# A change to a kernel

A Trainium2 kernel in raw Bass. Each change is traced through the code before it is run; then its result is given, and at the end why.

## The inputs

From the reference program:

~~~python
kernel_name = 'mk_adj_ffn_d2_adj_r2_3fa361'
~~~

The reference program's inputs, by name, type and shape:

~~~text
x: float32 [4096, 128]
adj: int32 [4096, 4096]
L0_gnn_inlayer2: float32 [4096, 128]
L0_gnn_W: float32 [128, 128]
L0_gnn_b: float32 [128]
L0_gnn_w1: float32 [128]
L0_gnn_b1: float32 [1]
L0_gnn_w2: float32 [128]
L0_gnn_b2: float32 [1]
L0_ffn_sW1: float32 [128, 128]
L0_ffn_sb1: float32 [128]
L0_ffn_sW2: float32 [128, 128]
L0_ffn_sb2: float32 [128]
L0_ffn_sW3: float32 [128, 128]
L0_ffn_sb3: float32 [128]
L0_ffn_eW1: float32 [4, 128, 128]
L0_ffn_eb1: float32 [4, 128]
L0_ffn_eW2: float32 [4, 128, 64]
L0_ffn_eb2: float32 [4, 64]
L0_ffn_eW3: float32 [4, 64, 128]
L0_ffn_eb3: float32 [4, 128]
L0_ffn_gW: float32 [128, 4]
L0_ffn_gb: float32 [4]
L1_gnn_Wq: float32 [128, 128]
L1_gnn_Wk: float32 [128, 128]
L1_gnn_Wv: float32 [128, 128]
L1_gnn_weightr: float32 [128, 128]
L1_gnn_weightd: float32 [128, 128]
L1_gnn_bias: float32 [128]
L1_ffn_hl_w: float32 [4, 32, 128]
L1_ffn_hl_b: float32 [4, 32]
L1_ffn_wq: float32 [4, 4, 32, 32]
L1_ffn_wk: float32 [4, 32, 32]
L1_ffn_wv: float32 [4, 32, 32]
L1_ffn_gate_w: float32 [4, 4, 128]
L1_ffn_gate_b: float32 [4, 4]
L1_ffn_ln_g: float32 [32]
L1_ffn_ln_b: float32 [32]
L1_ffn_fc1_w: float32 [32, 32]
L1_ffn_fc1_b: float32 [32]
L1_ffn_fc2_w: float32 [32, 32]
L1_ffn_fc2_b: float32 [32]
L1_ffn_fnorm_g: float32 [32]
L1_ffn_fnorm_b: float32 [32]
L1_ffn_fgate_w: float32 [4, 128]
~~~

## The kernel

This version passes the check below. Parts that the changes do not touch are left out, as marked.

~~~python
from contextlib import ExitStack
import concourse.bass as bass
from concourse import mybir
ALU = mybir.AluOpType
ACT = mybir.ActivationFunctionType
AX = mybir.AxisListType
F32 = mybir.dt.float32
BF16 = mybir.dt.bfloat16
F16 = mybir.dt.float16
I32 = mybir.dt.int32
P = 128
N = 4096
D = 128
NT = N // P
CT = 4
CW = CT * P
# ... lines 17 to 24 left out
S_HIDDEN, E_HIDDEN, N_EXP = 128, 64, 4
class Count:
    def __init__(self, sem, per=0, credit=0):
        self.sem, self.per, self.credit = sem, per, credit
# ... lines 29 to 31 left out
    def __init__(self, eng, sem, turn=0, per=0):
        self.eng, self.sem, self.base, self.k, self.per = eng, sem, turn * per, 0, per
# ... lines 34 to 68 left out
def stage_layernorm(k, tag, Y, YT=None, load=None):
    nc = k.nc
    EPS = 1e-5
    with ExitStack() as ctx:
        bn = k.sb(ctx, f"{tag}_bn", [P, NT, 6], F32)
        st = k.sb(ctx, f"{tag}_st", [P, 5, NT], F32)
        pt = k.ps(ctx, f"{tag}_pt", [P, 2, CW])
# ... lines 76 to 79 left out
        with nc.Block() as block:
# ... lines 81 to 107 left out
            def _(act):
                act.wait_ge(var_in, 1)
                nc.scalar.activation(std, var, ACT.Sqrt).then_inc(std_out, 1)
                if YT is not None:
                    for c in range(NC):
                        act.wait_ge(turned, c + 1)
                        nc.scalar.activation(YT[:, c * CW:(c + 1) * CW], pt[:, c % 2], ACT.Copy).then_inc(moved, 1)
            if YT is not None:
                @block.tensor
                def _(pe):
                    for c in range(NC):
# ... lines 119 to 121 left out
                        for t in range(CT):
                            mm = nc.tensor.matmul(pt[:, c % 2, t * P:(t + 1) * P], Y[:, c * CT + t, :],
# ... lines 124 to 136 left out
        pF = k.ps(ctx, "gat_pF", [P, 2, CW])
        pS = k.ps(ctx, "gat_pS", [P, D + 1])
        loaded, steps, prod = k.sem("gatv_loaded"), k.sem("gatv_steps"), k.sem("gatv_A_done")
        f_done, rows, moved, summed = k.sem("gatv_f"), k.sem("gatv_rows"), k.sem("gatv_moved"), k.sem("gatv_sum")
        sv_done, filled = k.sem("gatv_sv"), k.sem("gatv_filled")
        def load(sp):
            sp.dma_start(W[:], a["W"]).then_inc(loaded, 16)
            for i, v in enumerate((a["w1"], a["w2"], a["b"])):
                sp.dma_start(cols[:, i:i + 1], v.rearrange("(p o) -> p o", o=1)).then_inc(loaded, 16)
            for i, v in enumerate((a["b1"], a["b2"])):
                sp.dma_start(cols[:, 3 + i:4 + i], v.rearrange("(o p) -> o p", o=1).broadcast_to([P, 1])).then_inc(loaded, 16)
            sp.dma_start(in2[:], a["inlayer2"].rearrange("(t p) f -> p t f", p=P)).then_inc(loaded, 16)
        stage_layernorm(k, "ln0", g.V[:, :, 0:D], load=load)
        with nc.Block() as block:
            @block.gpsimd
            def _(pool):
                pool.memset(g.row0[:], 0.0).then_inc(filled, 1)
                pool.wait_ge(filled, 1)
                pool.memset(g.row0[0:1, :], 1.0).then_inc(filled, 1)
                pool.memset(g.V[:, :, D:D + 1], 1.0).then_inc(filled, 1)
            @block.tensor
            def _(pe):
                pe.wait_ge(loaded, 16 * 7)
                for i in range(2):
                    w = cols[:, i:i + 1].broadcast_to([P, P])
                    nc.tensor.matmul(pA[:, i], w, W[:], start=(i == 0), stop=True, skip_group_check=True)
                for i in range(2):
                    w = cols[:, i:i + 1].broadcast_to([P, P])
                    mm = nc.tensor.matmul(pk[:, i:i + 1], w, cols[:, 2:3], start=(i == 0), stop=True, skip_group_check=True)
                mm.then_inc(prod, 1)
                pe.wait_ge(filled, 3)
                for t in range(NT):
                    mm = nc.tensor.matmul(pS[:], k.ones[:], g.V[:, t, :], start=(t == 0), stop=(t == NT - 1))
                mm.then_inc(summed, 1)
                for i in range(2):
                    pe.wait_ge(f_done, i + 1)
                    for c in range(NC):
                        n = i * NC + c
                        if n >= 2:
                            pe.wait_ge(moved, n - 1)
                        for t in range(CT):
                            f = g.fcol[:, i, c * CT + t:c * CT + t + 1].broadcast_to([P, P])
                            mm = nc.tensor.matmul(pF[:, n % 2, t * P:(t + 1) * P], f, k.ident[:],
                                                  start=(t == 0), stop=True, skip_group_check=True)
                        mm.then_inc(rows, 1)
            @block.scalar
            def _(act):
                for i, dst in enumerate((g.f1row, g.f2row)):
                    for c in range(NC):
                        n = i * NC + c
                        act.wait_ge(rows, n + 1)
                        nc.scalar.activation(dst[:, c * CW:(c + 1) * CW], pF[:, n % 2], ACT.Copy).then_inc(moved, 1)
            @block.vector
            def _(dve):
                ch = Chain(dve, steps)
                dve.wait_ge(prod, 1)
                ch.link(dve.tensor_copy(Ab[:], pA[:]))
                ch.link(dve.tensor_tensor(kap[:], pk[:], cols[:, 3:5], ALU.add))
                dve.wait_ge(loaded, 16 * 7)
                for i in range(2):
                    w = Ab[:, i:i + 1, :].broadcast_to([P, NT, D])
                    ch.link(dve.tensor_tensor(sq[:], in2[:], w, ALU.mult))
                    ch.link(dve.tensor_reduce(g.fcol[:, i], sq[:], AX.X, ALU.add))
                    dve.tensor_scalar(g.fcol[:, i], g.fcol[:, i], kap[:, i:i + 1], None, ALU.add).then_inc(f_done, 1)
                dve.wait_ge(f_done, 2)
                ch.link(dve.tensor_scalar(g.f2s[:, 0], g.fcol[:, 1], SLOPE, None, ALU.mult))
                ch.link(dve.tensor_scalar(g.f2s[:, 1], g.fcol[:, 1], 1 - SLOPE, None, ALU.mult))
                dve.wait_ge(summed, 1)
                dve.tensor_copy(g.sumV[:], pS[:]).then_inc(sv_done, 1)
def stage_gat(k, g, adj):
    nc = k.nc
    QW = N // 4
    QN = 4 * CT
    AS = 4
# ... lines 211 to 217 stand in the diff
        NM = k.sb(ctx, "gat_nm", [P, 2, CT, N], BF16)
        L = k.sb(ctx, "gat_logits", [P, LS, CW], F32)
        Pr = k.sb(ctx, "gat_probs", [P, PSL, CW], F32)
        f1c = k.sb(ctx, "gat_f1c", [P, 2, CW], F32)
        mx = k.sb(ctx, "gat_mx", [P, CT, 4], F32)
        m4 = k.sb(ctx, "gat_m4", [P, 4, CT], F32)
        ecol = k.sb(ctx, "gat_ecol", [P, CT], F32)
        erow = k.sb(ctx, "gat_erow", [1, 2, CW], F32)
        Mrow = k.sb(ctx, "gat_Mrow", [P, 2, CW], BF16)
        rd = k.sb(ctx, "gat_rd", [P, CT], F32)
        pm = k.ps(ctx, "gat_pm", [P, 2, QW])
        pt = k.ps(ctx, "gat_pt", [P, TS, CW])
        po = k.ps(ctx, "gat_po", [P, CT, 2 * P])
        adj_in = [k.sem(f"gat_adj_in{s}") for s in range(AS)]
        converted = Count(k.sem("gat_converted"), QN, AS)
        biased = Count(k.sem("gat_biased"), RING)
        reduced = Count(k.sem("gat_reduced"), RING, 2)
        mcol = Count(k.sem("gat_mcol"), 1)
        steps = k.sem("gat_steps")
        rsteps = k.sem("gat_rsteps")
        f1_here = Count(k.sem("gat_f1_here"), 1)
        masked = Count(k.sem("gat_masked"), NT)
        logits = Count(k.sem("gat_logits_done"), NT)
        summed = Count(k.sem("gat_added"), NT, TS)
        probs = Count(k.sem("gat_probs_done"), NT, LS)
        used = Count(k.sem("gat_probs_used"), NT, PSL)
        out_done = Count(k.sem("gat_out"), 1)
        out_moved = Count(k.sem("gat_out_moved"), CT, CT)
        def chunk_plan(prepare):
            plan = []
            for j in range(NT):
# ... lines 249 to 255 stand in the diff
            return [p[1:] for p in sorted(plan, key=lambda p: p[0])]
        with nc.Block() as block:
            @block.sync
            def _(sp):
                with sp.Fori(0, NC) as c:
                    for q in range(QN):
                        t, w, s = q // 4, q % 4, q % AS
                        sp.wait_ge(converted.sem, converted.after(c, q + 1 - AS))
                        sp.dma_start(A[:, s], adj[bass.ds((c * CT + t) * P, P), w * QW:(w + 1) * QW]).then_inc(adj_in[s], 16)
            @block.vector
            def _(dve):
                dve.sem_inc(converted.sem, AS)
                dve.sem_inc(reduced.sem, 2)
                dve.sem_inc(summed.sem, TS)
                dve.sem_inc(out_moved.sem, CT)
                def convert(c, q, par):
                    t, w, s = q // 4, q % 4, q % AS
                    dve.wait_ge(adj_in[s], 16 * (c * (QN // AS) + (q // AS + 1)))
                    dve.tensor_scalar(NM[:, par, t, w * QW:(w + 1) * QW], A[:, s], 0.0, None, ALU.is_le).then_inc(converted.sem, 1)
                def piece(c, q):
                    dve.wait_ge(biased.sem, biased.after(c, q + 1))
                    dve.tensor_reduce(mx[:, q // 4, q % 4:q % 4 + 1], pm[:, q % 2], AX.X, ALU.max).then_inc(reduced.sem, 1)
                    if q < QN - 1:
                        return
                    ch = Chain(dve, steps, c, 6)
                    dve.wait_ge(reduced.sem, reduced.after(c, QN))
                    F, z, M, Mn = (m4[:, i] for i in range(4))
                    ch.link(dve.tensor_reduce(F, mx[:], AX.X, ALU.max))
                    ch.link(dve.tensor_scalar(ecol[:], F, -BIG / 2, None, ALU.is_lt))
                    ch.link(dve.tensor_scalar(F, F, FLOOR, None, ALU.max))
                    ch.link(dve.tensor_tensor(z, F, g.fcol[:, 0, bass.ds(c * CT, CT)], ALU.add))
                    ch.link(dve.tensor_scalar(M, z, SLOPE, None, ALU.mult))
                    ch.link(dve.tensor_tensor(M, M, z, ALU.max))
                    dve.scalar_tensor_tensor(out=Mn, in0=g.fcol[:, 0, bass.ds(c * CT, CT)], scalar=SLOPE, in1=M,
                                             op0=ALU.mult, op1=ALU.subtract).then_inc(mcol.sem, 1)
                def row(c, i, par):
                    s = (QN + i) % 2
                    dve.wait_ge(biased.sem, biased.after(c, QN + i + 1))
                    if i == 0:
                        dve.tensor_copy(Mrow[:, par], pm[:, s, 0:CW]).then_inc(reduced.sem, 1)
                        return
                    dve.tensor_copy(erow[:, par], pm[0:1, s, 0:CW]).then_inc(reduced.sem, 1)
                    dve.tensor_scalar(k.lone[:, bass.ds(c * CT, CT)], ecol[:], 1.0, None, ALU.mult).then_inc(rsteps, 1)
                    dve.tensor_scalar(f1c[:, par:par + 1], g.f1row[:, bass.ds(c * CW, CW)].unsqueeze(1), 1.0, None,
                                      ALU.mult).then_inc(f1_here.sem, 1)
                def chunk(c, par, prepare):
                    for what, i in chunk_plan(prepare):
                        if what == "mask":
                            s = i % TS
                            dve.wait_ge(masked.sem, masked.after(c, i + 1))
                            dve.wait_ge(logits.sem, logits.after(c, i + 1))
                            dve.tensor_tensor(L[:, i % LS], pt[:, s], L[:, i % LS], ALU.add).then_inc(summed.sem, 1)
                        elif what == "convert":
                            convert(c + 1, i, 1 - par)
                        elif what == "piece":
                            piece(c + 1, i)
                        elif what == "row":
                            row(c + 1, i, 1 - par)
                        elif what == "finish":
                            dve.wait_ge(out_done.sem, out_done.after(c, 1))
                            dve.reciprocal(rd[:], po[:, :, D]).then_inc(rsteps, 1)
                            dve.wait_ge(rsteps, 2 * c + (3 if prepare else 2))
                            for t in range(CT):
                                xt = k.X[:, bass.ds(c * CT + t, 1), :]
                                dve.scalar_tensor_tensor(out=xt, in0=po[:, t:t + 1, 0:D], scalar=rd[:, t:t + 1], in1=xt,
                                                         op0=ALU.mult, op1=ALU.add).then_inc(out_moved.sem, 1)
                for q in range(QN + 1):
                    if q < QN:
                        convert(0, q, 0)
                    if q >= 1:
                        piece(0, q - 1)
                for i in range(2):
                    row(0, i, 0)
                with dve.Fori(0, NC // 2 - 1) as m:
# ... lines 330 to 335 left out
            def _(act):
                act.sem_inc(probs.sem, LS)
                def chunk(c, par):
                    def logit(j):
                        act.wait_ge(probs.sem, probs.after(c, j + 1 - LS))
# ... lines 341 to 345 left out
                    for j in range(NT):
# ... lines 347 to 349 left out
                        act.wait_ge(used.sem, used.after(c, j + 1 - PSL))
                        nc.scalar.activation(Pr[:, j % PSL], L[:, j % LS], ACT.Exp,
                                             bias=g.f2s[:, 0, j:j + 1]).then_inc(probs.sem, 1)
# ... lines 353 to 357 left out
            def _(pe):
                pe.sem_inc(used.sem, PSL)
# ... lines 360 to 382 left out
                def mask(c, j, par):
                    pe.wait_ge(summed.sem, summed.after(c, j + 1 - TS))
                    if j == 0:
                        pe.wait_ge(reduced.sem, reduced.after(c, RING))
                    nc.tensor.matmul(pt[:, j % TS], g.row0[:], Mrow[:, par], start=True, stop=False, skip_group_check=True)
                    for t in range(CT):
                        mm = nc.tensor.matmul(pt[:, j % TS, t * P:(t + 1) * P], NM[:, par, t, j * P:(j + 1) * P], k.negbig[:],
                                              start=False, stop=(t == CT - 1), skip_group_check=True)
                    mm.then_inc(masked.sem, 1)
                def values(c, i):
                    pe.wait_ge(probs.sem, probs.after(c, i + 1))
                    if i == 0:
                        pe.wait_ge(out_moved.sem, out_moved.after(c, 0))
                    for t in range(CT):
                        mm = nc.tensor.matmul(po[:, t, 0:D + 1], Pr[:, i % PSL, t * P:(t + 1) * P], g.V[:, i, :],
# ... lines 398 to 466 left out
def stage_moe(k, a, Y, YT):
    nc = k.nc
    U = 1 + N_EXP
    with ExitStack() as ctx:
        W1 = k.sb(ctx, "moe_W1", [P, U, P], F32)
        W2 = k.sb(ctx, "moe_W2", [P, U, P], F32)
        W3 = k.sb(ctx, "moe_W3", [P, U, P], F32)
        b1 = k.sb(ctx, "moe_b1", [P, U], F32)
        b2 = k.sb(ctx, "moe_b2", [P, U], F32)
# ... lines 476 to 490 left out
        h1 = Count(k.sem("moe_h1"), U, 2)
        r1 = Count(k.sem("moe_r1"), U, 2)
        h2 = Count(k.sem("moe_h2"), U, 2)
        r2 = Count(k.sem("moe_r2"), U, 2)
        h3 = Count(k.sem("moe_h3"), U, 2)
        added = Count(k.sem("moe_added"), U, 2)
# ... lines 497 to 504 left out
        def load(sp):
            sp.dma_start(W1[:, 0], a["sW1"]).then_inc(loaded, 16)
            sp.dma_start(W1[:, 1:U], a["eW1"].rearrange("e i o -> i e o")).then_inc(loaded, 16)
            sp.dma_start(W2[:, 0], a["sW2"]).then_inc(loaded, 16)
            sp.dma_start(W2[:, 1:U, 0:E_HIDDEN], a["eW2"].rearrange("e i o -> i e o")).then_inc(loaded, 16)
            sp.dma_start(W3[:, 0], a["sW3"]).then_inc(loaded, 16)
            sp.dma_start(W3[0:E_HIDDEN, 1:U], a["eW3"].rearrange("e i o -> i e o")).then_inc(loaded, 16)
            sp.dma_start(W3[E_HIDDEN:E_HIDDEN + 1, 1:U], a["eb3"].rearrange("(a e) o -> a e o", a=1)).then_inc(loaded, 16)
            sp.dma_start(b1[:, 0:1], a["sb1"].rearrange("(p o) -> p o", o=1)).then_inc(loaded, 16)
            sp.dma_start(b1[:, 1:U], a["eb1T"]).then_inc(loaded, 16)
            sp.dma_start(b2[:, 0:1], a["sb2"].rearrange("(p o) -> p o", o=1)).then_inc(loaded, 16)
            sp.dma_start(b2[0:E_HIDDEN, 1:U], a["eb2T"]).then_inc(loaded, 16)
# ... lines 517 to 524 left out
        with nc.Block() as block:
# ... lines 526 to 529 left out
            def _(pe):
# ... lines 531 to 539 left out
                with pe.Fori(0, NC) as c:
# ... lines 541 to 557 left out
                    for u in range(U):
                        if u + 1 < U:
# ... lines 560 to 563 left out
                    third(U - 1)
            @block.scalar
            def _(act):
                act.wait_ge(exp_in, 1)
                nc.scalar.activation(G[:], G[:], ACT.Exp).then_inc(exp_out, 1)
                act.wait_ge(w_in, 1)
                nc.scalar.activation(sm[:, 3], sm[:, 3], ACT.Exp).then_inc(w_out, 1)
# ... lines 571 to 574 left out
                with act.Fori(0, NC) as c:
# ... lines 576 to 585 left out
                    for u in range(U):
                        if u + 1 < U:
# ... lines 588 to 590 left out
            def _(dve):
# ... lines 592 to 617 left out
                with dve.Fori(0, NC) as c:
                    ch = Chain(dve, steps2, c, 1 + CT * U)
                    ch.link(dve.tensor_scalar(cc[:], coef[:, bass.ds(c * CT, CT), :], 1.0, None, ALU.mult))
                    for u in range(U):
# ... lines 622 to 634 left out
def stage_graph_attention(k, a):
    nc = k.nc
    H, DH = G_HEADS, G_DH
# ... lines 638 to 640 left out
    PSL = 4
    LAG = 3
    U = H * NT
    KB = DH + 32
    with ExitStack() as outer:
# ... lines 646 to 654 left out
        with ExitStack() as ctx:
# ... lines 656 to 683 left out
            with nc.Block() as block:
# ... lines 685 to 715 left out
                @block.scalar
                def _(act):
                    for n, (h, s, c) in enumerate(units):
                        cols = slice(c * CW, (c + 1) * CW)
                        act.wait_ge(projected, n + 1)
                        if s == 0:
                            nc.scalar.activation(qA[:, h, cols], pp[:, n % 2], ACT.Copy, scale=DH ** -0.5).then_inc(his, 2)
                        else:
                            nc.scalar.activation(kA[:, h, cols], pp[:, n % 2], ACT.Copy).then_inc(his, 1)
                            nc.scalar.activation(kB[0:DH, h, cols], pp[0:DH, n % 2], ACT.Copy).then_inc(his, 1)
                    for c in range(NC):
                        act.wait_ge(vals, c + 1)
                        nc.scalar.activation(V[:, c * CT:(c + 1) * CT, :, DH:2 * DH], pv[:, c % 2], ACT.Copy).then_inc(vhigh, 1)
                @block.vector
                def _(dve):
                    for n, (h, s, c) in enumerate(units):
                        cols = slice(c * CW, (c + 1) * CW)
                        dve.wait_ge(his, 2 * (n + 1))
                        if s == 0:
                            dve.scalar_tensor_tensor(out=qB[0:DH, h, cols], in0=pp[0:DH, n % 2], scalar=DH ** -0.5,
                                                     in1=qA[0:DH, h, cols], op0=ALU.mult, op1=ALU.subtract).then_inc(los, 1)
                        else:
                            dve.tensor_tensor(kA[DH:P, h, cols], pp[DH:P, n % 2], kA[DH:P, h, cols],
                                              ALU.subtract).then_inc(los, 1)
                    for c in range(NC):
                        tiles = slice(c * CT, (c + 1) * CT)
                        dve.wait_ge(vhigh, c + 1)
                        dve.tensor_tensor(V[:, tiles, :, 0:DH], pv[:, c % 2], V[:, tiles, :, DH:2 * DH], ALU.subtract).then_inc(vmoved, 1)
                    dve.wait_ge(vsum, 1)
                    dve.tensor_copy(sums[:], ps[:]).then_inc(vsum_ok, 1)
                    dve.wait_ge(vsum_ok, 1)
                    dve.tensor_copy(sumV[:], sums[:, :, DH:2 * DH + 1]).then_inc(vsum_ok, 1)
                    dve.wait_ge(vsum_ok, 2)
                    dve.tensor_tensor(sumV[:, :, 0:DH], sumV[:, :, 0:DH], sums[:, :, 0:DH], ALU.add).then_inc(vsum_ok, 1)
        with ExitStack() as ctx:
            A = k.sb(ctx, "ga_adj", [P, AS, QW], I32)
            NM = k.sb(ctx, "ga_nm", [P, 2, CT, N], BF16)
            Pr = k.sb(ctx, "ga_probs", [P, PSL, CW], F32)
            Ph = k.sb(ctx, "ga_probs_hi", [P, PSL, CW], F16)
            Pl = k.sb(ctx, "ga_probs_lo", [P, PSL, CW], F16)
            mx = k.sb(ctx, "ga_mx", [P, H, CT, 4], F32)
            mc = k.sb(ctx, "ga_mc", [P, H, CT], F32)
            ms = k.sb(ctx, "ga_ms", [P, H, CT, 2], F16)
            ident16 = k.sb(ctx, "ga_ident16", [P, P], F16)
            uA = k.sb(ctx, "ga_uA", [P, CW], F32)
            uB = k.sb(ctx, "ga_uB", [DH + 1, CW], F32)
            lone = k.sb(ctx, "ga_lone", [1, CW], F32)
            rd = k.sb(ctx, "ga_rd", [P, CT], F32)
            Z = k.sb(ctx, "ga_Z", [P, 2, CT, D], F32)
            pm = k.ps(ctx, "ga_pm", [P, 2, QW])
            pt = k.ps(ctx, "ga_pt", [P, 2, CW])
            poA = k.ps(ctx, "ga_poA", [P, CW])
            poB = k.ps(ctx, "ga_poB", [DH + 1, CW])
            def pieces(h):
                return [("max", h, q) for q in range(QN)]
            def outputs(at, h):
                return [(at, ("output", h, 0))]
            def ring_with_next():
                uses = [("row", 1, 0)] + pieces(0) + pieces(1)[:2] + [("row", 0, 0)] + pieces(1)[2:]
                uses.insert(len(uses) // 2 + 4, ("output", 0, 0))
                return uses + [("output", 1, 0)]
            RING = len(ring_with_next())
            AHEAD = RING - 3
            assert RING % 2 == 0
            ahead = pieces(0) + pieces(1)[:2] + [("row", 0, 0)] + pieces(1)[2:]
            last_ring = [("row", 1, 0), ("output", 0, 0), ("output", 1, 0)]
            def chunk_plan(ring):
                plan = []
                for u in range(U):
                    plan += [(u, "scores", u), (u + LAG + 0.2, "values", u)]
                for h in range(H):
                    end = (h + 1) * NT - 1 + LAG
                    plan += [(end + 0.25, "lone", h), (end + 0.3, "sums_out", h)]
                step = (U + 1.0) / RING
                full = len(ring) == RING
# ... lines 791 to 796 stand in the diff
                    at += 0.01
                for q in range(QN if full else 0):
                    plan.append(((q + 0.1) * step, "convert", q))
                return [p[1:] for p in sorted(plan, key=lambda p: p[0])]
            def slot(i):
                return (AHEAD + i) % 2
            adj_in = [k.sem(f"ga_adj_in{s}") for s in range(AS)]
            converted = Count(k.sem("ga_converted"), QN, AS)
            scored = Count(k.sem("ga_scored"), RING, AHEAD)
            reduced = Count(k.sem("ga_reduced"), RING, 2 + AHEAD)
            mcol = Count(k.sem("ga_mcol"), 4 * H, 4 * H)
            trans = Count(k.sem("ga_trans"), U)
            probs = Count(k.sem("ga_probs_done"), U, 2)
            highs = Count(k.sem("ga_highs"), U, 2)
            lows = Count(k.sem("ga_lows"), U)
            used = Count(k.sem("ga_probs_used"), U, PSL)
            out_done = Count(k.sem("ga_out"), H, 1)
            moved_a = Count(k.sem("ga_moved_a"), H, 1)
            moved_b = Count(k.sem("ga_moved_b"), H, 1)
            steps = k.sem("ga_steps")
            made = k.sem("ga_made")
            with nc.Block() as block:
                @block.sync
                def _(sp):
                    with sp.Fori(0, NC) as c:
                        for q in range(QN):
                            t, w, s = q // 4, q % 4, q % AS
                            sp.wait_ge(converted.sem, converted.after(c, q + 1 - AS))
                            sp.dma_start(A[:, s], a["adj"][bass.ds((c * CT + t) * P, P), w * QW:(w + 1) * QW]).then_inc(adj_in[s], 16)
                @block.gpsimd
                def _(pool):
                    pool.memset(ident16[:], 0.0).then_inc(made, 1)
                    pool.wait_ge(made, 1)
                    pool.affine_select(out=ident16[:], in_=ident16[:], compare_op=ALU.not_equal, fill=1.0, base=0,
                                       pattern=[[-1, P]], channel_multiplier=1).then_inc(made, 1)
                @block.vector
                def _(dve):
                    dve.sem_inc(converted.sem, AS)
                    dve.sem_inc(reduced.sem, 2)
                    dve.sem_inc(moved_b.sem, 1)
                    def convert(c, q, par):
                        t, w, s = q // 4, q % 4, q % AS
                        dve.wait_ge(adj_in[s], 16 * (c * (QN // AS) + (q // AS + 1)))
                        dve.tensor_scalar(NM[:, par, t, w * QW:(w + 1) * QW], A[:, s], 0.0, None,
                                          ALU.is_le).then_inc(converted.sem, 1)
                    def use_ring(c, ring, i, first=0):
                        what, h, q = ring[i]
                        k_ = i + first
                        to = c + 1 if first == 0 else c
                        dve.wait_ge(scored.sem, scored.after(c, k_ + 1))
                        if what == "max":
                            dve.tensor_reduce(mx[:, h, q // 4, q % 4:q % 4 + 1], pm[:, slot(k_)], AX.X, ALU.max).then_inc(reduced.sem, 1)
                            if q == QN - 1:
                                done = 4 * h - (4 * H if first else 0)
                                dve.wait_ge(reduced.sem, reduced.after(c, k_ + 1))
                                dve.tensor_reduce(mc[:, h], mx[:, h], AX.X, ALU.max).then_inc(mcol.sem, 1)
                                dve.wait_ge(mcol.sem, mcol.after(c, done + 1))
                                dve.tensor_scalar(mc[:, h], mc[:, h], -M16_MAX, M16_MAX, ALU.max, ALU.min).then_inc(mcol.sem, 1)
                                dve.wait_ge(mcol.sem, mcol.after(c, done + 2))
                                dve.tensor_copy(ms[:, h, :, 0], mc[:, h]).then_inc(mcol.sem, 1)
                                dve.wait_ge(mcol.sem, mcol.after(c, done + 3))
                                dve.tensor_tensor(ms[:, h, :, 1], mc[:, h], ms[:, h, :, 0], ALU.subtract).then_inc(mcol.sem, 1)
                        elif what == "row":
                            cols = bass.ds((to if h == 0 else c) * CW, CW)
                            if h == 1:
                                dve.tensor_scalar(lone[:], pm[0:1, slot(k_), CW:QW], 1.0, None, ALU.mult).then_inc(steps, 1)
                            dve.tensor_scalar(qB[DH:DH + 2, h:h + 1, cols], pm[0:2, slot(k_):slot(k_) + 1, 0:CW], -1.0, None,
                                              ALU.mult).then_inc(reduced.sem, 1)
                        else:
                            o = pm[:, slot(k_)].rearrange("p (t n) -> p t n", t=CT)
                            z = Z[:, h]
                            ch = Chain(dve, steps, c, 9)
                            ch.k = 1 + 2 * h
                            ch.link(dve.reciprocal(rd[:], o[:, :, D]))
                            ch.link(dve.tensor_tensor(z, o[:, :, 0:D], rd[:].unsqueeze(2).broadcast_to([P, CT, D]), ALU.mult))
# ... lines 872 to 878 left out
                    def chunk(c, ring, par):
                        for what, i in chunk_plan(ring):
# ... lines 881 to 891 left out
                            if what == "scores" and i == U - 1:
                                low(c, U - 1)
                    def low(c, u):
                        dve.wait_ge(highs.sem, highs.after(c, u + 1))
                        dve.wait_ge(probs.sem, probs.after(c, u + 1))
                        dve.tensor_tensor(Pl[:, u % PSL], Pr[:, u % PSL], Ph[:, u % PSL], ALU.subtract).then_inc(lows.sem, 1)
# ... lines 898 to 910 left out
                def _(act):
                    act.sem_inc(probs.sem, 2)
                    act.sem_inc(highs.sem, 2)
                    act.sem_inc(moved_a.sem, 1)
                    with act.Fori(0, NC) as c:
                        act.get_value_cache().nocache = True
                        for what, i in chunk_plan(last_ring):
                            if what == "scores":
                                act.wait_ge(trans.sem, trans.after(c, i + 1))
                                act.wait_ge(used.sem, used.after(c, i + 1 - PSL))
                                nc.scalar.activation(Pr[:, i % PSL], pt[:, i % 2], ACT.Exp).then_inc(probs.sem, 1)
                                nc.scalar.activation(Ph[:, i % PSL], pt[:, i % 2], ACT.Exp).then_inc(highs.sem, 1)
# ... lines 923 to 926 left out
                def _(pe):
                    pe.sem_inc(used.sem, PSL)
# ... lines 929 to 965 left out
                    def scores(c, u, par):
                        h, j = u // NT, u % NT
                        pe.wait_ge(probs.sem, probs.after(c, u + 1 - 2))
# ... lines 969 to 973 left out
                        dst = pt[:, u % 2].unsqueeze(1)
# ... lines 975 to 978 left out
                        for t in range(CT):
                            mm = nc.tensor.matmul(pt[:, u % 2, t * P:(t + 1) * P], NM[:, par, t, j * P:(j + 1) * P],
                                                  k.negbig[:], start=False, stop=(t == CT - 1), skip_group_check=True)
                        mm.then_inc(trans.sem, 1)
                    def values(c, u):
# ... lines 984 to 988 left out
                        nc.tensor.matmul(poA[:], V[:, j, h, 0:2 * DH], Ph[:, u % PSL], start=(j == 0), stop=(j == NT - 1),
                                         skip_group_check=True)
                        nc.tensor.matmul(poB[:], V[:, j, h, DH:2 * DH + 1], Pl[:, u % PSL], start=(j == 0), stop=False,
                                         skip_group_check=True)
                        nc.tensor.matmul(poB[DH:DH + 1], V[:, j, h, 2 * DH:2 * DH + 1], Ph[:, u % PSL], start=False,
# ... lines 994 to 1015 left out
def stage_self_attention(k, a, ctx_out):
    nc = k.nc
    H, E, DH = F_HEADS, F_EXP, F_DH
# ... lines 1019 to 1026 left out
    PSL = 4
    LAG = 2
# ... lines 1029 to 1031 left out
    with ExitStack() as outer:
# ... lines 1033 to 1138 left out
        with ExitStack() as ctx:
# ... lines 1140 to 1144 left out
            Pr = k.sb(ctx, "sa_probs", [P, PSL, CW], F32)
# ... lines 1146 to 1152 left out
            pt = k.ps(ctx, "sa_pt", [P, 2, CW])
# ... lines 1154 to 1157 left out
            VALUES_AT = 0.3
# ... lines 1159 to 1176 left out
            RING = len(ring)
            AHEAD = RING - ahead_from
            assert RING % 2 == 0 and len(rows_in(ring)) == NC
# ... lines 1180 to 1188 left out
            scored = Count(k.sem("sa_scored"), RING, AHEAD)
            reduced = Count(k.sem("sa_reduced"), RING, 2 + AHEAD)
# ... lines 1191 to 1195 left out
            probs = Count(k.sem("sa_probs_done"), T0[NC], 2)
            used = Count(k.sem("sa_used"), T0[NC], PSL)
# ... lines 1198 to 1204 left out
            def turn_plan():
                plan = []
                for c in range(NC):
                    for j in range(TU[c]):
                        u = T0[c] + j
                        pair = u - u % 2
                        plan += [(pair + 0.01 * (u % 2), "scores", c, j), (pair + LAG + VALUES_AT + 0.01 * (u % 2), "values", c, j)]
                    end = T0[c + 1] - 2 + LAG + VALUES_AT
# ... lines 1213 to 1215 left out
                step = (T0[NC] + 1.0) / RING
                for i, use in enumerate(ring):
                    at = i * step
                    if i >= RING - 2:
                        at = max(at, T0[NC] - 2 + LAG + VALUES_AT + 0.15)
                    if i == rows[-3]:
                        at += 1.2
                    if at % 2 < VALUES_AT + 0.15:
                        at += VALUES_AT + 0.15 - at % 2
                    plan.append((at, "ring", i))
                return [p[1:] for p in sorted(plan, key=lambda p: p[0])]
            plan = turn_plan()
            ahead_plan = [("ring", i) for i in range(ahead_from, RING)]
# ... lines 1229 to 1237 left out
            with nc.Block() as block:
# ... lines 1239 to 1269 left out
                def _(pe):
                    pe.sem_inc(used.sem, PSL)
# ... lines 1272 to 1311 left out
                    def values(g, c, j):
                        u = T0[c] + j
                        o = first_query(c, j)
                        pe.wait_ge(probs.sem, probs.after(g, u + 1))
                        if j < 2:
                            pe.wait_ge(summed_out.sem, summed_out.after(g, c))
                        b = 64 * (j % 2)
                        mm = nc.tensor.matmul(po[b:b + VW, o:CW], Vc[:, j], Pr[:, u % PSL, o:CW], start=(j < 2),
                                              stop=(j >= TU[c] - 2), skip_group_check=True)
                        mm.then_inc(used.sem, 1)
                    def scores(g, c, j, par):
                        u = T0[c] + j
                        o = first_query(c, j)
                        pe.wait_ge(probs.sem, probs.after(g, u + 1 - 2))
                        if j == 0:
                            done = [i for i in rows if ring[i][1] == c][0]
                            pe.wait_ge(reduced.sem, reduced.after(g, done + 1 - (RING if done >= ahead_from else 0)))
                        q = QS[0:KR, par, c * CW + o:(c + 1) * CW]
                        diag = j >= c * CT
                        mm = nc.tensor.matmul(pt[:, u % 2, o:CW], KS[0:KR, par, j * P:(j + 1) * P], q, start=True,
                                              stop=not diag, skip_group_check=True)
                        if diag:
                            d = (j - c * CT) * P
                            mm = nc.tensor.matmul(pt[:, u % 2, o:d + P], k.identb[:], causT[:, P - (d - o):2 * P],
                                                  start=False, stop=True, skip_group_check=True)
                        mm.then_inc(trans.sem, 1)
                    def by_token(g, c):
                        pe.wait_ge(summed_out.sem, summed_out.after(g, c + 1))
                        pe.wait_ge(zout.sem, zout.after(g, c))
                        for t in range(CT):
                            mm = nc.tensor.matmul(pz[:, t], OT[:, t * P:(t + 1) * P], two[:, bass.ds(g * (AW + 1), P)],
                                                  start=(t == 0), stop=True, skip_group_check=True)
                        mm.then_inc(zin.sem, 1)
                    for _, i in ahead_plan:
                        use_ring(-1, 0, i, 1)
                    with pe.Fori(0, H) as n:
                        pe.get_value_cache().nocache = True
                        with pe.Fori(0, E // 2) as m:
                            pe.get_value_cache().nocache = True
                            for par in range(2):
                                g = pe.snap(n * E + m * 2 + par)
                                g_next = pe.snap((n * E + m * 2 + par + 1) % G)
                                if par == 0:
                                    pe.wait_ge(values_in.sem, values_in.after(n, 1))
                                for what, *args in plan:
                                    if what == "scores":
                                        scores(g, *args, par)
                                    elif what == "values":
                                        values(g, *args)
                                    elif what == "ring":
                                        use_ring(g, g_next, *args, par)
                                    elif what == "by_token":
                                        by_token(g, *args)
                @block.scalar
                def _(act):
                    act.sem_inc(probs.sem, 2)
                    def high(g, i, par):
                        s, w = ring[i][1:]
                        act.wait_ge(scored.sem, scored.after(g, i + 1))
                        dst = (QS if s else KS)[0:MR, 1 - par, w * QW:(w + 1) * QW]
                        nc.scalar.activation(dst, pm[0:MR, i % 2], ACT.Copy, scale=SCALE if s else 1.0).then_inc(his.sem, 1)
                    for _, i in ahead_plan:
                        if ring[i][0] == "project":
                            high(-1, i, 1)
                    with act.Fori(0, H) as n:
                        act.get_value_cache().nocache = True
                        with act.Fori(0, E // 2) as m:
                            act.get_value_cache().nocache = True
                            for par in range(2):
                                g = act.snap(n * E + m * 2 + par)
                                for what, *args in plan:
                                    if what == "ring" and ring[args[0]][0] == "project":
                                        high(g, args[0], par)
                                    elif what == "scores":
# ... lines 1386 to 1394 stand in the diff
                def _(dve):
                    dve.sem_inc(reduced.sem, 2)
                    dve.sem_inc(zout.sem, 1)
                    dve.sem_inc(mixed.sem, 2 * E)
                    dve.memset(po[:], 0.0).then_inc(summed_out.sem, 1)
                    def low(g, i, par):
                        s, w = ring[i][1:]
                        cols = slice(w * QW, (w + 1) * QW)
                        dve.wait_ge(his.sem, his.after(g, i + 1 - ahead_from))
                        if s == 0:
                            lo = slice(DH, 2 * DH)
                            dve.tensor_tensor(KS[lo, 1 - par, cols], pm[lo, i % 2], KS[lo, 1 - par, cols],
                                              ALU.subtract).then_inc(reduced.sem, 1)
                        else:
                            lo = slice(2 * DH, MR)
                            dve.scalar_tensor_tensor(out=QS[lo, 1 - par, cols], in0=pm[lo, i % 2], scalar=SCALE,
                                                     in1=QS[lo, 1 - par, cols], op0=ALU.mult, op1=ALU.subtract).then_inc(reduced.sem, 1)
                    def use_ring(g, i, par):
                        what, c, r = ring[i]
                        if what == "project":
                            low(g, i, par)
                            return
                        dve.wait_ge(scored.sem, scored.after(g, i + 1))
                        if what == "row":
                            dve.tensor_scalar(QS[MR:KR, parity_of(i, par), c * CW:(c + 1) * CW], pm[0:1, i % 2, 0:CW], -1.0, None,
                                              ALU.mult).then_inc(reduced.sem, 1)
                            return
                        t, w, a0, a1 = piece(c, r)
                        dve.tensor_reduce(mx[:, c % 2, t, w:w + 1], pm[:, i % 2, 0:a1 - a0], AX.X, ALU.max).then_inc(reduced.sem, 1)
                        if i == last_piece[c]:
                            at = [x for x in rows if ring[x][1] == c][0]
                            over = 0
                            if at < i:
                                over = 1
                            nth = row_count(at) + over * NC
                            m = mc[:, nth % 2]
                            dve.wait_ge(reduced.sem, reduced.after(g, i + 1))
                            dve.tensor_reduce(m, mx[:, c % 2, :, 0:c // 2 + 1], AX.X, ALU.max).then_inc(mcol.sem, 1)
                            dve.wait_ge(mcol.sem, mcol.after(g, 3 * (nth - 1) - 2))
                            dve.tensor_scalar(m, m, -M16_MAX, M16_MAX, ALU.max, ALU.min).then_inc(mcol.sem, 1)
                            dve.wait_ge(mcol.sem, mcol.after(g, 3 * (nth - 1) - 1))
                            dve.tensor_copy(mh[:, nth % 2], m).then_inc(mcol.sem, 1)
                    def sums_out(g, c, par):
                        dve.wait_ge(used.sem, used.after(g, T0[c + 1]))
                        dve.wait_ge(zin.sem, zin.after(g, c))
                        dve.tensor_tensor(OT[:], po[0:KR], NP[:, par, c * CW:(c + 1) * CW], ALU.mult).then_inc(summed_out.sem, 1)
                    def results(g, e, c):
                        dve.wait_ge(zin.sem, zin.after(g, c + 1))
                        dve.reciprocal(rd[:], pz[:, :, AW]).then_inc(rds, 1)
                        if c == 0:
                            dve.wait_ge(mixed.sem, e_free(e))
                        dve.wait_ge(rds, g * NC + (c + 1))
                        dve.tensor_tensor(ATT[:, bass.ds(e, 1), c * CT:(c + 1) * CT, :], pz[:, :, 0:AW].unsqueeze(1),
                                          rd[:].unsqueeze(2).broadcast_to([P, CT, AW]).unsqueeze(1), ALU.mult).then_inc(zout.sem, 1)
                    dve.tensor_copy(Vc[:], V[:, :, 0]).then_inc(values_in.sem, 1)
                    for _, i in ahead_plan:
                        use_ring(-1, i, 1)
                    with dve.Fori(0, H) as n:
                        dve.get_value_cache().nocache = True
                        def e_free(e):
                            return n * (2 * E) + e + 1
                        with dve.Fori(0, E // 2) as m:
                            dve.get_value_cache().nocache = True
                            for par in range(2):
                                e = dve.snap(2 * m + par)
                                g = dve.snap(n * E + m * 2 + par)
                                dve.wait_ge(x_in.sem, x_in.after(g, 5 * 16))
                                for what, *args in plan:
                                    if what == "ring":
                                        use_ring(g, *args, par)
                                    elif what == "sums_out":
                                        sums_out(g, *args, par)
                                    elif what == "results":
                                        results(g, e, *args)
# ... lines 1469 to 1478 left out
def stage_feed_forward(k, a, SX, MIX):
# ... lines 1480 to 1484 left out
    with ExitStack() as ctx:
# ... lines 1486 to 1498 left out
        pt = k.ps(ctx, "ff_pt", [P, 2, CW])
# ... lines 1500 to 1513 left out
        with nc.Block() as block:
# ... lines 1515 to 1532 left out
            def _(pe):
                pe.wait_ge(loaded, 16 * 9)
                def turn(n, c):
# ... lines 1536 to 1539 left out
                    for t in range(CT):
                        mm = nc.tensor.matmul(pt[:, u % 2, t * P:(t + 1) * P], FN[:, c * CT + t], k.ident[:], start=(t == 0),
# ... lines 1542 to 1572 left out
            def _(act):
# ... lines 1574 to 1581 left out
                for c in range(NC + 1):
                    if c < NC:
                        act.wait_ge(turned, c + 1)
                        nc.scalar.activation(FT[:, c * CW:(c + 1) * CW], pt[:, c % 2], ACT.Copy).then_inc(tmoved, 1)
# ... lines 1586 to 1590 left out
                for c in range(NC):
                    act.wait_ge(turned, NC + c + 1)
                    nc.scalar.activation(FT[:, c * CW:(c + 1) * CW], pt[:, c % 2], ACT.Copy).then_inc(tmoved, 1)
                act.wait_ge(e_in, 1)
                nc.scalar.activation(lg[:], lg[:], ACT.Exp).then_inc(e_out, 1)
# ... lines 1596 to 1718 left out
~~~

## The check

Each version is built for the chip and then run in the instruction-level simulator with its race detector on. The run must end, and the outputs must be finite and agree with the reference within bounds. A version can fail by a data race, a semaphore race, a deadlock, NaN or inf, wrong values, a read of memory that it has not written, or a refusal by the build. The simulator fills memory that was never written with NaN and refuses most reads of bytes that still belong to an earlier tile.

## Change 1, to the kernel above

~~~diff
--- before.py
+++ after.py
@@ -211,7 +211,7 @@
     TS = 2
     LS = 4
     PSL = 4
-    LAG = 2
+    LAG = 3
     RING = QN + 2
     with ExitStack() as ctx:
         A = k.sb(ctx, "gat_adj", [P, AS, QW], I32)
@@ -249,7 +249,7 @@
                 plan += [(j, "mask", j), (j + LAG + 0.2, "values", j)]
             plan += [(NT - 1 + LAG + 0.3, "finish", 0)]
             if prepare:
-                step = (NT - 2.0) / RING
+                step = (NT + 0.0) / RING
                 for q in range(QN):
                     plan += [((q + 0.1) * step, "convert", q), ((q + 1.0) * step, "piece", q)]
                 plan += [(NT - 1.5, "row", 0), (NT - 0.5, "row", 1)]
@@ -791,6 +791,8 @@
                 at = 0.0
                 for i, (what, h, q) in enumerate(ring):
                     at = max(at, (i + 0.3) * step if full else 0.3)
+                    if full and i >= RING - 3:
+                        at = max(at, U - 1 + LAG + 0.4)
                     if what == "output":
                         at = max(at, (h + 1) * NT - 1 + LAG + 1.3)
                     plan.append((at, "ring", i))
@@ -1386,9 +1388,13 @@
                                         c, j = args
                                         u = T0[c] + j
                                         o = first_query(c, j)
+                                        n = 2 if j - j % 2 < c * CT else 1
+                                        if n == 2 and j % 2 == 0:
+                                            continue
                                         act.wait_ge(trans.sem, trans.after(g, u + 1))
                                         act.wait_ge(used.sem, used.after(g, u + 1 - PSL))
-                                        nc.scalar.activation(Pr[:, u % PSL, o:CW], pt[:, u % 2, o:CW], ACT.Exp).then_inc(probs.sem, 1)
+                                        p, s = (u - n + 1) % PSL, (u - n + 1) % 2
+                                        nc.scalar.activation(Pr[:, p:p + n, o:CW], pt[:, s:s + n, o:CW], ACT.Exp).then_inc(probs.sem, n)
                         act.wait_ge(e_in, n + 1)
                         nc.scalar.activation(lg[:], lg[:], ACT.Exp).then_inc(e_out, 1)
                 @block.vector
~~~

### Trace

1. Hunks in order.
 - Hunk 1: `stage_gat` gets `LAG = 3`. It moves "values" and "finish" in the plan, touching `Pr`, `po`, `used`, `probs`.
 - Hunk 2: its `step` becomes `(NT + 0.0) / RING`, moving "convert" and "piece" (`NM`, `pm`, `mx`).
 - Hunk 3: in `stage_graph_attention`, the last three uses of a full ring move to at least `U - 1 + LAG + 0.4` (`pm`, `mx`, `mc`, `ms`).
 - Hunk 4: in `stage_self_attention`, ScalarE's exponentials run two units at a time over `pt`, `Pr`, `trans`, `used`, `probs`. A Python name `n` is assigned, along with `p` and `s`.

2. Hunk 1: can four `Pr` slots carry a lag of 3? The order on TensorE is mask 3, values 0, mask 4, values 1. Exp 4 waits `used.after(c, 4 + 1 - PSL)`, that is values 0, which stands before mask 4. Values 0 needs only exp 0. Mask 4 needs sum 2, which comes before that. At the tail, values 31 sits at 34.2 and finish at 34.3. There is no cycle on the printed waits; the ScalarE look-ahead (lines 347 to 349) is left out.

3. Hunk 2: QN = 16 and RING = 18, so step = 32/18 = 1.778. Convert 15 lands at 26.8, piece 15 at 28.4, row 0 at 30.5, row 1 at 31.5, finish at 34.3. Pieces still precede rows and rows precede finish, so `rsteps` reaches 2c + 2 before the reciprocal makes it 2c + 3, matching the wait `2 * c + (3 if prepare else 2)`. Piece 8 falls at 16.0, on mask 16; the sort is stable, and the mask was appended first. This closes.

4. Hunk 3: with two heads (the ring names rows 0 and 1) the ring has 1 + 16 + 2 + 1 + 14 + 2 = 36 uses. Indices 33 and 34 are head 1's pieces 14 and 15; 35 is output 1. U = 64, so they move to 66.4 and 66.41, after values 63 (66.2), lone (66.25) and sums_out (66.3). Output 1 is at 67.3. Ring order is unchanged, so the `scored`, `reduced` and `mcol` counts keep their sequence. Head 1's `ms` is next needed by ring use 0 of the next chunk, which follows. `last_ring` is not full and is untouched. No fault shows.

5. Hunk 4, slots: are the pairs aligned? `c * CT` is a multiple of 4, so a pair is wholly on or wholly off the diagonal, provided `T0` is even. The pair-based plan fits that, but the `T0` lines are left out. For u = 5: p = 0, s = 0, so the call reads `pt[:, 0:2]` and writes `Pr[:, 0:2]`. It waits for trans 6 and used 2, which covers both values 0 and values 1. `probs` rises by 2.

6. Hunk 4, TensorE side: the order is S0 S1 S2 S3 V0 V1 S4 S5. S1 waits for exp −1, not exp 0, so both scores of a pair can be issued before their joint exponential. After a pair off the diagonal, the next two scores wait for counts that the pair's increment of 2 supplies. Ring uses are pushed to at least 0.45 past an even time, so none falls inside a pair. A two-bank PSUM read is legal: the Trainium skill, Advanced Engine Details, allows reading multiple banks with one instruction.

7. Hunk 4, names: does the new `n` collide with anything? The enclosing lines are `with act.Fori(0, H) as n:`, then `for par in range(2):` with `g = act.snap(n * E + m * 2 + par)`, and after them `act.wait_ge(e_in, n + 1)`. The assignment `n = 2 if ... else 1` is inline in the same function, not inside a nested `def`. It therefore rebinds the head loop's variable while the body is being traced.

8. Trace by hand. For par = 0, `g` is built from the true head register, so expert 0 is right. The last "scores" item handled is a diagonal unit of the last c (c = NC − 1), so `n` is left at 1. For par = 1, `g` is `1 * E + m * 2 + 1` whatever the head. In head 0 with m = 0 that is E + 1 where it should be 1.

9. Consequence: in that second body, ScalarE waits `trans.after(E + 1, u + 1)`, or `scored.after(E + 1, i + 1)` in `high`. With `per = T0[NC]` units per turn this is E whole turns ahead. TensorE, which keeps its own correct `g = 1`, issues the first two scores and then stops at `probs.after(1, 1)`, since ScalarE produces nothing. VectorE stalls on `his` or `scored`. No engine can raise the counts that ScalarE waits for. The following `act.wait_ge(e_in, n + 1)` is also a constant 2, but it is never reached.

10. Weighing: hunks 1 to 3 only reorder work and close on the printed lines. The shadowed `n` is certain on every schedule and strikes at the second expert of head 0, before any wrong value can come out. The forecast is a hang in self-attention.

Verdict before the run: it deadlocks (chance of passing: 3 in 100).

### Result

The version deadlocked.

~~~text
DeadlockException: Deadlock detected!
simulate(): machine quiescent with 11 timeline(s) still parked — deadlock:
  Core 0: PE waits for ACT, ACT waits for PE.
  The program has branches, so an instruction said to be still to come may never run.
  Core 0: PE is stuck at I-33728 (Matmult, kernel.py:1333): sa_probs_done (Sem223) is 146 and must be >= 147. ACT I-40687 (Activation, kernel.py:1397) adds 1 on each pass of its loop, and ACT is stuck in that loop at I-52738; 175 more instructions would add to it.
  Core 0: ACT is stuck at I-52738 (FusedRegOps, just before kernel.py:1397): sa_trans (Sem222) is 146 and must be >= 721. PE I-27607 (Matmult, kernel.py:1337) adds 1 on each pass of its loop, and PE is stuck in that loop at I-33728; 287 more instructions would add to it.
  Core 0: SP is stuck at I-51547 (FusedRegOps, just before kernel.py:1246): sa_scored (Sem216) is 124 and must be >= 200. PE I-27646 (Matmult, kernel.py:1301) adds 1 on each pass of its loop, and PE is stuck in that loop at I-33728; 191 more instructions would add to it.
  Core 0: PL is stuck at I-27438 (TensorTensor, kernel.py:1264): sa_
~~~

## Trying a fix

Steps 7 to 9 found it. ACT's `sa_trans` target 721 is 5 * 144 + 1, turn 5 with E = 4, while PE's `sa_probs_done` target 147 is 2 + 144 + 1, turn 1. The pair width needs its own name; `n` must stay the head register.

~~~diff
--- before.py
+++ after.py
@@ -1389,11 +1389,11 @@
                                         u = T0[c] + j
                                         o = first_query(c, j)
-                                        n = 2 if j - j % 2 < c * CT else 1
-                                        if n == 2 and j % 2 == 0:
+                                        width = 2 if j - j % 2 < c * CT else 1
+                                        if width == 2 and j % 2 == 0:
                                             continue
                                         act.wait_ge(trans.sem, trans.after(g, u + 1))
                                         act.wait_ge(used.sem, used.after(g, u + 1 - PSL))
-                                        p, s = (u - n + 1) % PSL, (u - n + 1) % 2
-                                        nc.scalar.activation(Pr[:, p:p + n, o:CW], pt[:, s:s + n, o:CW], ACT.Exp).then_inc(probs.sem, n)
+                                        p, s = (u - width + 1) % PSL, (u - width + 1) % 2
+                                        nc.scalar.activation(Pr[:, p:p + width, o:CW], pt[:, s:s + width, o:CW], ACT.Exp).then_inc(probs.sem, width)
                         act.wait_ge(e_in, n + 1)
                         nc.scalar.activation(lg[:], lg[:], ACT.Exp).then_inc(e_out, 1)
~~~

With `width` separate, `g` and the later `act.wait_ge(e_in, n + 1)` use the loop's register again, so ScalarE and TensorE count the same turn. The paired exponential still waits for both scores and for the values that free both `Pr` slots, and adds 2 for two units. The remaining risk is a fault in a later turn or stage that the hang hid; the printed waits show none, so a pass is likely. Chance of passing: 90 in 100.

The patched version passed the check.

The patched version passes the check, so the separate name `width` cures the hang, and no second fault shows. It adds no wait and gives up nothing of the change; hunks 1 to 3 and the paired exponentials ran together, so none is proven alone. It was not run on a chip. The figures 144 and E = 4 rest on left-out lines and are inferred from the message.

## Why change 1 failed

The rule is Python name binding: an assignment to `n` inside `with act.Fori(0, H) as n:`, in the same function, makes every later line that reads `n` get the new value in place of the head register. Before the change, no printed line of that loop assigned `n`, so both unrolled bodies and `act.wait_ge(e_in, n + 1)` read the register. ScalarE's wait for a `sa_trans` count that nothing can raise is in the emitted program, so a chip would hang too (not run).

The trace in hindsight. Steps 7 to 9 decided it. Step 9's two issued scores and its stop at `probs.after(1, 1)` are borne out. Its other branch, a stall in `high`, was not the one met: ScalarE is parked on `sa_trans`. The claim about VectorE stays open. Step 2's "Values 0 needs only exp 0" is false: for `i == 0`, `values` in `stage_gat` also waits for `out_moved.after(c, 0)`. That wait has no part in the hang.

Step 5 rested on the left-out `T0` lines and step 2 on ScalarE's left-out look-ahead. The patched version keeps hunks 1 to 3 and the paired exponentials, so its pass settles those doubts for the simulator. No second fault was named.

To carry over. When a change assigns a Python name inside a traced loop body, check whether the same function already binds that name, for instance as the register of an enclosing `Fori`, and whether any line traced later, such as the next unrolled copy or a line after the inner loop, still needs the old value.
